# A change to a kernel

A Trainium2 kernel in Tile. Each change is traced through the code before it is run; then its result is given, and at the end why.

## The kernel

This version passes the check below.

~~~python
import math
from contextlib import ExitStack
from itertools import chain
import concourse.bass as bass
import concourse.tile as tile
from concourse import mybir
from concourse.masks import make_identity
from concourse._compat import with_exitstack
F32 = mybir.dt.float32
AF = mybir.ActivationFunctionType
ALU = mybir.AluOpType
AX = mybir.AxisListType
PSUM = bass.MemoryType.PSUM
P = 128
EPS = 1e-5
CLIP_K = 54
LOWEST = -3.4e38
@with_exitstack
def decoder_layer(
    ctx: ExitStack,
    tc: tile.TileContext,
    x: bass.AP,
    xT: bass.AP,
    mem: bass.AP,
    memT: bass.AP,
    wqk: bass.AP,
    wqk_s: bass.AP,
    bqkv: bass.AP,
    wv: bass.AP,
    wv_s: bass.AP,
    wo: bass.AP,
    wo_s: bass.AP,
    bo: bass.AP,
    xwq: bass.AP,
    xwo: bass.AP,
    wgu: bass.AP,
    wdn: bass.AP,
    out: bass.AP,
):
    nc = tc.nc
    B, S, D = x.shape
    M = mem.shape[1]
    H = wqk.shape[0]
    KD = D // P
    NT = S // P
    NK = M // P
    NI = wgu.shape[0]
    BLK = 32
    NB = P // BLK
    GH = 4
    GW = GH * P
    NG = H // GH
    HK, HS, HD = KD // 2, S // 2, D // 2
    HSCALE = 1.0 / math.sqrt(P)
    const = ctx.enter_context(tc.tile_pool(name="const", bufs=1))
    small = ctx.enter_context(tc.tile_pool(name="small", bufs=6))
    sb = ctx.enter_context(tc.tile_pool(name="sb", bufs=1))
    ps = ctx.enter_context(tc.tile_pool(name="ps", bufs=2, space=PSUM))
    def bank(tag, name):
        return ps.tile([P, 512], F32, tag=tag, name=name)
    def double(name, shape=(2, 512)):
        return ps.tile([P, *shape], F32, tag="z", name=name)
    def place(tag, shape, name):
        return sb.tile([P, *shape], F32, tag=tag, name=name)
    ident = const.tile([P, P], F32, name="ident")
    make_identity(nc, ident)
    eps = const.tile([P, 1], F32, name="eps")
    nc.vector.memset(eps, EPS)
    bqkv_sb = const.tile([P, 3 * H + 4], F32, name="bqkv_sb")
    bq_sb, bk_sb, bv_sb = (bqkv_sb[:, n * H : (n + 1) * H] for n in range(3))
    cs = bqkv_sb[:, 3 * H :]
    coef = const.tile([P, 1], F32, name="coef")
    ALEFT = lambda a, c: {1: a[0], 2: a[1], 3: c[3], 4: a[3], 5: c[0], 6: c[1], 7: c[2]}
    BRIGHT = lambda b, c: {1: b[0], 2: b[2], 3: b[3], 4: c[3], 5: c[0], 6: c[1], 7: c[2]}
    def combine_a(eng, a, c):
        a00, a01, a10, a11 = a
        c = [c[:, n] for n in range(4)]
        eng.tensor_tensor(c[0], a10, a11, ALU.add)
        eng.tensor_tensor(c[1], c[0], a00, ALU.subtract)
        eng.tensor_tensor(c[2], a00, a10, ALU.subtract)
        eng.tensor_tensor(c[3], a01, c[1], ALU.subtract)
        return ALEFT(a, c)
    def combine_b(eng, b, c):
        b00, b01, b10, b11 = b
        c = [c[:, n] for n in range(4)]
        eng.tensor_tensor(c[0], b01, b00, ALU.subtract)
        eng.tensor_tensor(c[1], b11, c[0], ALU.subtract)
        eng.tensor_tensor(c[2], b11, b01, ALU.subtract)
        eng.tensor_tensor(c[3], b10, c[1], ALU.subtract)
        return BRIGHT(b, c)
    def blocks(w):
        k, n = w.shape[1] // 2, w.shape[2] // 2
        return w[:, :k, :n], w[:, :k, n:], w[:, k:, :n], w[:, k:, n:]
    def blocks_t(w):
        a00, a10, a01, a11 = blocks(w)
        return a00, a01, a10, a11
    def blocks_pair(w):
        k = w.shape[1] // 2
        return w[:, :k, 0, :], w[:, k:, 0, :], w[:, :k, 1, :], w[:, k:, 1, :]
    def sums_a(eng, a, c, steps):
        for n, w in enumerate(steps):
            a00, a01, a10, a11 = (f[:, w] for f in a)
            eng.tensor_tensor(c[0][n], a10, a11, ALU.add)
            eng.tensor_tensor(c[1][n], c[0][n], a00, ALU.subtract)
            yield
            eng.tensor_tensor(a10, a00, a10, ALU.subtract)
            eng.tensor_tensor(c[2][n], a01, c[1][n], ALU.subtract)
            yield
    def sums_b(eng, b, c):
        b00, b01, b10, b11 = b
        eng.tensor_tensor(c[0], b01, b00, ALU.subtract)
        eng.tensor_tensor(c[1], b11, c[0], ALU.subtract)
        eng.tensor_tensor(b01, b11, b01, ALU.subtract)
        eng.tensor_tensor(c[2], b10, c[1], ALU.subtract)
        return BRIGHT(b, (c[0], c[1], b01, c[2]))
    def chunks(f):
        return f if isinstance(f, list) else [f[:, k, :] for k in range(f.shape[1])]
    open_product = []
    seven_count = [0]
    def close():
        if open_product:
            open_product.pop()()
    def seven(name, stat, mov, cols, on_second, on_first, bias=(0.0, 0.0), late=False):
        n = seven_count[0] % 2
        seven_count[0] += 1
        r = bank("r", f"r{name}")[:, :HS]
        z = double(f"z{name}", (4, HS))
        u = place(f"u{n}", (3, HS), f"u{name}")
        def product(i, o, start=True):
            left, right = chunks(stat[i]), chunks(mov[i])
            for k in range(len(left)):
                nc.tensor.matmul(
                    o,
                    left[k][:, cols],
                    right[k],
                    start=start and k == 0,
                    stop=k == len(left) - 1,
                    skip_group_check=not start,
                )
        def keep(i, at):
            nc.scalar.activation(u[:, i, :], r, AF.Identity, bias=at)
        if late:
            product(2, z[:, 1, :])
        product(1, r)
        keep(0, bias[0])
        if not late:
            product(2, z[:, 1, :])
        product(5, z[:, 2, :])
        product(6, r, False)
        keep(1, bias[0])
        close()
        product(7, r, False)
        keep(2, bias[1])
        product(4, z[:, 0, :])
        on_second(z[:, 0::2, :], u[:, 2:3, :].to_broadcast([P, 2, HS]))
        def rest():
            product(3, z[:, 2, :], False)
            on_first(z[:, 1:3, :], u[:, 0:2, :])
        open_product.append(rest)
    res, rb, xts, xcs = {}, {}, {}, {}
    def load_xT(b):
        xt = place(f"xT{b}", (KD, S), f"x0T{b}")
        for n in range(2):
            nc.sync.dma_start(
                out=xt[:, n * HK : (n + 1) * HK, :],
                in_=xT[b, n * HD : (n + 1) * HD, :].rearrange("(k p) s -> p k s", p=P),
            )
        xts[b] = xt
    def combine_x(eng, b, name):
        xcs[b] = combine_b(eng, blocks(xts[b]), place(f"xc{b}", (4, HK, HS), f"{name}c{b}"))
    def load_residual():
        bo_sb = place("mt", (D,), "bo_sb")
        nc.sync.dma_start(out=bo_sb, in_=bo.to_broadcast([P, D]))
        for b in range(B):
            rb[b] = place(f"res{b}", (NT, D), f"res{b}")
            nc.sync.dma_start(out=rb[b], in_=x[b].rearrange("(t p) d -> p t d", p=P))
            for t in range(NT):
                res[b, t] = rb[b][:, t, :]
                nc.gpsimd.tensor_tensor(res[b, t], res[b, t], bo_sb, ALU.add)
    def load_const():
        nc.sync.dma_start(out=bqkv_sb, in_=bqkv)
    def coefficient():
        alpha = const.tile([P, 1], F32, name="alpha")
        nc.scalar.activation(alpha, cs[:, 2:3], AF.Exp, scale=-1.0)
        tau = const.tile([P, 1], F32, name="tau")
        nc.scalar.activation(tau, cs[:, 3:4], AF.Exp)
        beta = const.tile([P, 1], F32, name="beta")
        nc.vector.tensor_scalar_add(alpha, alpha, 1.0)
        nc.vector.reciprocal(alpha, alpha)
        nc.vector.tensor_mul(coef, alpha, cs[:, 0:1])
        nc.vector.tensor_scalar(beta, alpha, -1.0, 1.0, ALU.mult, ALU.add)
        nc.vector.tensor_mul(beta, beta, cs[:, 1:2])
        nc.vector.tensor_add(coef, coef, beta)
        nc.vector.tensor_scalar_mul(coef, coef, D**-0.5)
        nc.vector.tensor_mul(coef, coef, tau)
    def transpose_tokens(b, name):
        xt = place(f"xT{b}", (KD, S), f"{name}{b}")
        pts2 = [double(f"{name}ps{b}_{n}") for n in range(HK)]
        pt = [pts2[k // 2][:, k % 2, :] for k in range(KD)]
        for t in range(NT):
            for k in range(KD):
                nc.tensor.transpose(
                    pt[k][:, t * P : (t + 1) * P], res[b, t][:, k * P : (k + 1) * P], ident
                )
        for k in range(KD):
            if k % 2:
                nc.scalar.copy(xt[:, k, :], pt[k])
            else:
                nc.vector.tensor_copy(xt[:, k, :], pt[k])
        xts[b] = xt
    def turn(tiles, kc, tmps, dests, order=None):
        tg = NT // len(tmps)
        for g, tmp in zip(order or range(len(tmps)), tmps):
            for n in range(tg):
                nc.vector.transpose(
                    tmp[:, :, :, n, :].rearrange("p n k c -> p k n c"),
                    tiles[g * tg + n].rearrange("p (k n a) -> p k n a", n=NB, a=BLK),
                )
            for i in range(NB):
                for n in range(NB):
                    nc.sync.dma_start(
                        out=dests[i][n * BLK : (n + 1) * BLK, g, :, :],
                        in_=tmp[i * BLK : (i + 1) * BLK, n, :, :, :].rearrange("a k t c -> a k (t c)"),
                    )
            yield
    def turn_x(b, tmp, tag, name):
        xt = place(tag, (NB, KD, P), f"{name}{b}")
        for _ in turn(
            [res[b, t] for t in range(NT)],
            KD,
            [place(tmp, (NB, KD, NT, BLK), f"{name}t{b}")],
            [xt[:, i : i + 1, :, :] for i in range(NB)],
        ):
            pass
        xts[b] = xt
    def combine_turned(eng, b, tag, name):
        x4 = [
            xts[b][:, 2 * h : 2 * h + 2, k * HK : (k + 1) * HK, :].rearrange("p i k c -> p k i c")
            for k in range(2)
            for h in range(2)
        ]
        xcs[b] = combine_b(eng, x4, place(tag, (4, HK, 2, P), f"{name}c{b}"))
    def in_order(a):
        return a.rearrange("p (t i c) -> p i t c", t=NT, i=NB)
    def turned(a):
        return a.rearrange("p (i t c) -> p i t c", t=NT, i=NB)
    def layernorm(b, name):
        mv = small.tile([P, NT, 2], F32, tag="mv", name=f"mv{name}{b}")
        for t in range(NT):
            st = small.tile([P, 6], F32, tag="st", name=f"st{name}{b}_{t}")
            nc.vector.bn_stats(st, res[b, t])
            nc.vector.bn_aggr(mv[:, t, :], st)
        sd = small.tile([P, NT], F32, tag="sd", name=f"sd{name}{b}")
        nc.scalar.activation(sd, mv[:, :, 1], AF.Sqrt, bias=eps)
        nc.vector.reciprocal(sd, sd)
        nb = small.tile([P, NT], F32, tag="nb", name=f"nb{name}{b}")
        nc.vector.scalar_tensor_tensor(nb, mv[:, :, 0], -1.0, sd, ALU.mult, ALU.mult)
        for t in range(NT):
            r = res[b, t]
            nc.scalar.activation(
                r, r, AF.Identity, bias=nb[:, t : t + 1], scale=sd[:, t : t + 1]
            )
    half_m = M // 2
    mems, memTs, xw, qts, sts, ats = {}, {}, {}, {}, {}, {}
    def load_memT(b):
        if b == 0:
            mt = place("mt", (KD, M), "memT0")
            nc.sync.dma_start(out=mt, in_=memT[b].rearrange("(k p) m -> p k m", p=P))
            memTs[b] = [mt[:, :HK, :], mt[:, HK:, :]]
        else:
            memTs[b] = []
            for n in range(2):
                mt = place(f"tq{n}", (HK, M), f"memT1_{n}")
                nc.sync.dma_start(
                    out=mt,
                    in_=memT[b, n * HD : (n + 1) * HD, :].rearrange("(k p) m -> p k m", p=P),
                )
                memTs[b].append(mt)
    def load_mem(b):
        if b == 0:
            mt = place("mt", (NK, D), "mem0")
            nc.sync.dma_start(out=mt, in_=mem[b].rearrange("(k p) f -> p k f", p=P))
            mems[b] = [mt[:, : NK // 2, :], mt[:, NK // 2 :, :]]
        else:
            mems[b] = []
            for n in range(2):
                mt = place(f"pt{n}", (NK // 2, D), f"mem1_{n}")
                nc.sync.dma_start(
                    out=mt,
                    in_=mem[b, n * half_m : (n + 1) * half_m, :].rearrange("(k p) f -> p k f", p=P),
                )
                mems[b].append(mt)
    def load_xw(name, w, tag, b=0):
        xw[name] = place(tag, (KD, D), f"{name}{b}")
        nc.sync.dma_start(out=xw[name], in_=w.rearrange("(k p) f -> p k f", p=P))
    def xquery(b, is_turned=True):
        qt = place(f"xc{b}", (KD, S), f"qt{b}")
        for m in range(KD):
            pq = bank("r", f"xq{b}_{m}")
            for k in range(KD):
                nc.tensor.matmul(
                    pq,
                    xw["wq"][:, k, m * P : (m + 1) * P],
                    xts[b][:, :, k, :] if is_turned else xts[b][:, k, :],
                    start=(k == 0),
                    stop=(k == KD - 1),
                )
            if is_turned:
                nc.scalar.copy(in_order(qt[:, m, :]), turned(pq))
            else:
                nc.scalar.copy(qt[:, m, :], pq)
        qts[b] = qt
    def put(dst, z, u, is_turned=True):
        if not is_turned:
            nc.vector.tensor_add(dst.rearrange("p (h s) -> p h s", h=2), z, u)
            return
        o = in_order(dst)
        for h in range(2):
            nc.vector.tensor_add(
                o[:, 2 * h : 2 * h + 2],
                *(f[:, h, :].rearrange("p (i t c) -> p i t c", t=NT, i=NB // 2) for f in (z, u)),
            )
    def seven_xquery(b, w_tag, q_tag, c_tags):
        w = xw["wq"]
        for k in range(KD):
            nc.scalar.activation(w[:, k, :], w[:, k, :], AF.Copy, scale=coef)
        wc = combine_a(nc.gpsimd, blocks_t(w), place(w_tag, (4, HK, HD), f"wqc{b}"))
        qt = place(q_tag, (KD, S), f"qt{b}")
        q4 = blocks_t(qt)
        c12 = place(c_tags[0], (2, HK, HS), f"qc{b}_12")
        c4 = place(c_tags[1], (HK, HS), f"qc{b}_4")
        for m in range(HK):
            def second(z, u, m=m):
                put(qt[:, HK + m, :], z, u)
            def first(z, u, m=m):
                put(qt[:, m, :], z, u)
                c = [c12[:, 0, m : m + 1]], [c12[:, 1, m : m + 1]], [c4[:, m : m + 1]]
                for _ in sums_a(nc.vector, q4, c, [slice(m, m + 1)]):
                    pass
            seven(f"xq{b}_{m}", wc, xcs[b], slice(m * P, (m + 1) * P), second, first)
        close()
        qts[b] = ALEFT(q4, (c12[:, 0], c12[:, 1], q4[2], c4))
    def combine_memT(b, tags):
        mts = []
        t4 = place(tags[2], (2, HK, HS), f"mT{b}_4")
        for n in range(2):
            g = slice(n * S, (n + 1) * S)
            b4 = [f[:, :, g][:, :, h] for f in memTs[b] for h in (slice(0, HS), slice(HS, S))]
            t12 = place(tags[n], (2, HK, HS), f"mT{b}_{n}")
            mts.append(sums_b(nc.gpsimd, b4, (t12[:, 0], t12[:, 1], t4[:, n])))
        memTs[b] = mts
    def seven_xscores(b):
        for s in range(NT // 2):
            for n in range(2):
                def add(z, u, s=s, n=n, h=1):
                    o = sts[b, 2 * h + s][:, n * S : (n + 1) * S]
                    put(o, z, u, False)
                seven(
                    f"xs{b}_{s}_{n}",
                    qts[b],
                    memTs[b][n],
                    slice(s * P, (s + 1) * P),
                    add,
                    lambda z, u, add=add: add(z, u, h=0),
                    late=s == 0 and n == 0,
                )
        close()
    def score_tiles(b, tags):
        t = 0
        for tag, n in tags:
            sti = place(tag, (n, M), f"s{b}_{t}")
            for k in range(n):
                sts[b, t] = sti[:, k, :]
                t += 1
    def xscores(b, t):
        s = sts[b, t]
        sc = double(f"xs{b}_{t}", (M,))
        for half in range(2):
            cols = slice(half * half_m, (half + 1) * half_m)
            for k in range(KD):
                nc.tensor.matmul(
                    sc[:, cols],
                    qts[b][:, k, t * P : (t + 1) * P],
                    memTs[b][k // HK][:, k % HK, cols],
                    start=(k == 0),
                    stop=(k == KD - 1),
                )
            nc.scalar.activation(s[:, cols], sc[:, cols], AF.Copy, scale=coef)
    def clip(b, t, tag):
        s = sts[b, t]
        top = small.tile([P, 8], F32, tag="top", name=f"top{b}_{t}")
        nc.vector.max(top, s)
        mx = small.tile([P, 1], F32, tag="mx", name=f"mx{b}_{t}")
        nc.vector.tensor_scalar_mul(mx, top[:, 0:1], -1.0)
        work = place(tag, (M,), f"work{b}_{t}")
        src = s
        for r in range((CLIP_K - 1) // 8):
            nc.vector.match_replace(work, top, src, LOWEST)
            src = work
            top = small.tile([P, 8], F32, tag="top", name=f"top{b}_{t}_{r}")
            nc.vector.max(top, work)
            yield
        at = (CLIP_K - 1) % 8
        e = work
        nc.scalar.activation(e, s, AF.Exp, bias=mx)
        sm = small.tile([P, 1], F32, tag="xsm", name=f"xsm{b}_{t}")
        nc.vector.scalar_tensor_tensor(
            s, s, top[:, at : at + 1], e, ALU.is_ge, ALU.mult, accum_out=sm
        )
        nc.vector.reciprocal(sm, sm)
        nc.scalar.activation(s, s, AF.Copy, scale=sm)
        yield
    def clips(b, tags):
        for n, t in enumerate(range(NT) if b == 0 else (0, 2, 1, 3)):
            yield from clip(b, t, tags[n % len(tags)])
    def turn_weights(b, tmps, tags):
        tg = NT // len(tmps)
        at = [
            place(tag, (NB // 2 * len(tmps), NK, tg * BLK), f"at{b}_{n}")
            for n, tag in enumerate(tags)
        ]
        ats[b] = [
            a[:, :, k : k + NK // 2, :].rearrange("p i k c -> p k i c")
            for k in (0, NK // 2)
            for a in at
        ]
        dests = [at[i // 2][:, i % 2 * len(tmps) : (i % 2 + 1) * len(tmps), :, :] for i in range(NB)]
        shaped = (place(tag, (NB, NK, tg, BLK), f"att{b}_{n}") for n, tag in enumerate(tmps))
        yield from turn([sts[b, t] for t in range(NT)], NK, list(shaped), dests, (0, 2, 1, 3))
    def transpose_weights(b, tags):
        at = []
        for k in range(NK):
            if k % (NK // 2) == 0:
                ath = place(tags[k // (NK // 2)], (NK // 2, S), f"at{b}_{k}")
                at.append(ath)
            if k % 2 == 0:
                trs = double(f"atr{b}_{k}")
            tr = trs[:, k % 2, :]
            for t in range(NT):
                nc.tensor.transpose(
                    tr[:, t * P : (t + 1) * P], sts[b, t][:, k * P : (k + 1) * P], ident
                )
            nc.scalar.copy(ath[:, k % (NK // 2), :], tr)
        ats[b] = [a[:, :, h] for a in at for h in (slice(0, HS), slice(HS, S))]
    def combine_mem(b, tags):
        hk = NK // 2
        a4 = [f[:, :, h] for f in mems[b] for h in (slice(0, HD), slice(HD, D))]
        a4 = a4[0], a4[2], a4[1], a4[3]
        c1, c2 = (place(tags[n], (hk, HD), f"mc{b}_{n}") for n in range(2))
        c4 = [place(tag, (hk // 2, HD), f"mc{b}_{tag}") for tag in tags[2:]] if len(tags) > 3 else None
        if c4 is None:
            t = place(tags[2], (hk, HD), f"mc{b}_2")
            c4 = [t[:, : hk // 2], t[:, hk // 2 :]]
        steps = [slice(k, k + 2) for k in range(0, hk, 2)]
        mems[b] = ALEFT(a4, (c1, c2, a4[2], [c[:, k] for c in c4 for k in range(hk // 2)]))
        yield from sums_a(
            nc.gpsimd, a4, ([c1[:, w] for w in steps], [c2[:, w] for w in steps], c4), steps
        )
    def combine_at(b, tags):
        shape = (NK // 2, HS) if b == 0 else (NK // 2, NT * 2, BLK)
        c = [place(tag, shape, f"atc{b}_{n}") for n, tag in enumerate(tags)]
        ats[b] = sums_b(nc.vector, ats[b], c)
    def xattend(b, ot_tags):
        oth = [place(tag, (2, S), f"xo{b}_{n}") for n, tag in enumerate(ot_tags)]
        ot = [t[:, n, :] for t in oth for n in range(2)]
        for m in range(HK):
            seven(
                f"xav{b}_{m}",
                mems[b],
                ats[b],
                slice(m * P, (m + 1) * P),
                lambda z, u, m=m: put(ot[HK + m], z, u, b == 1),
                lambda z, u, m=m: put(ot[m], z, u, b == 1),
            )
            yield
        close()
        for t in range(NT):
            po = bank("r", f"xpo{b}_{t}")
            for k in (0, 2, 3, 1):
                nc.tensor.matmul(
                    po,
                    ot[k][:, t * P : (t + 1) * P],
                    xw["wo"][:, k, :],
                    start=(k == 0),
                    stop=(k == 1),
                )
            nc.vector.tensor_add(res[b, t], po, res[b, t])
    phases = [(0, 0), (0, 1)] + [(g, b) for b in range(B) for g in range(1, NG)]
    units = [(g, b, j) for g, b in phases for j in range(GH)]
    half_way = (NG + 1) * GH
    last = len(phases) - 1
    def owner(p):
        return 0 if p == 1 else p
    def place_of_qk(u):
        return (u if u < GH else (u - GH) % 5) if u < half_way else (1, 2, 0)[(u - half_way) % 3]
    qkw, vw, ow, ks, qs, pts, vs, ots, raw = {}, {}, {}, {}, {}, {}, {}, {}, {}
    parts = {}
    scale_count = [0]
    def load(key, tag, shape, source, scales):
        w = place(tag, shape, "w" + key)
        nc.sync.dma_start(out=w, in_=source)
        raw[key] = (w, scales)
    def load_scales(key, n, queue):
        w, scales = raw[key]
        at, sv = scales[n]
        part = w if at is None else w[:, at, :]
        sct = place(f"sc{scale_count[0] % 3}", tuple(part.shape[1:]), f"s{key}_{n}")
        scale_count[0] += 1
        queue.dma_start(out=sct, in_=sv)
        parts[key, n] = (part, sct)
    def dequantise(eng, key, n=0):
        part, sct = parts.pop((key, n))
        k = part.shape[1] // 2
        for w in (slice(0, k), slice(k, None)) if eng is nc.gpsimd else (slice(None),):
            eng.tensor_tensor(part[:, w], part[:, w], sct[:, w], ALU.mult)
    def load_qk(u):
        g, b, j = units[u]
        h = g * GH + j
        load(f"qk{u}", f"wqk{place_of_qk(u)}", (KD, 2, P), wqk[h], [(None, wqk_s[h])])
    def load_v(p):
        g, b = phases[p]
        load(
            f"v{p}",
            "wv",
            (KD, GW),
            wv[:, g * GW : (g + 1) * GW].rearrange("(k p) f -> p k f", p=P),
            [(slice(n * HK, (n + 1) * HK), wv_s[g, n]) for n in range(2)],
        )
    def load_o(p):
        g, b = phases[p]
        load(
            f"o{p}",
            "v0" if p == last else "wo",
            (GH, D),
            wo[g * GW : (g + 1) * GW, :].rearrange("(k p) f -> p k f", p=P),
            [(slice(n * 2, (n + 1) * 2), wo_s[g, n]) for n in range(2)],
        )
    def combine_qk(eng, u):
        w = raw[f"qk{owner(u // GH) * GH + u % GH}"][0]
        qkw[u] = combine_a(eng, blocks_pair(w), place(f"wc{u % 2}", (4, HK, P), f"wc{u}"))
    def combine_v(eng, p):
        w = raw[f"v{owner(p)}"][0]
        vw[p] = combine_a(eng, blocks_t(w), place("cmb0", (4, HK, GW // 2), f"vc{p}"))
    def values(p):
        g, b = phases[p]
        wc = vw.pop(p)
        vt = place(f"v{p % 2}", (NT, GW), f"v{p}")
        vr = vt.rearrange("p (h s) (c f) -> p h s c f", h=2, c=2)
        for s in range(NT // 2):
            def second(z, u, s=s):
                nc.vector.tensor_add(vr[:, :, s, 1, :], z, u)
            def first(z, u, s=s):
                nc.vector.tensor_add(vr[:, :, s, 0, :], z, u)
            seven(f"v{p}_{s}", xcs[b], wc, slice(s * P, (s + 1) * P), second, first)
        vs[p] = vt
    def queries_keys(u):
        g, b, j = units[u]
        h = g * GH + j
        qt = place(f"q{u % 2}", (2, HS), f"q{u}")
        kt = place(f"k{u % 2}", (2, HS), f"k{u}")
        seven(
            f"qk{u}",
            qkw[u],
            xcs[b],
            slice(0, P),
            lambda z, c: nc.vector.tensor_add(kt, z, c),
            lambda z, c: nc.vector.tensor_add(qt, z, c),
            (bq_sb[:, h : h + 1], bk_sb[:, h : h + 1]),
        )
        qs[u], ks[u] = qt.rearrange("p n s -> p (n s)"), kt.rearrange("p n s -> p (n s)")
    def weights(u):
        q, k = qs.pop(u), ks.pop(u)
        tq = place(f"tq{u % 2}", (NB, NT, NT, BLK), f"tq{u}")
        for t in range(NT):
            if t % 2 == 0:
                scs = double(f"sc{u}_{t}")
                nms = small.tile([P, 2], F32, tag="nm", name=f"nm{u}_{t}")
                for n in range(2):
                    nc.tensor.matmul(
                        scs[:, n, :],
                        q[:, (t + n) * P : (t + n + 1) * P],
                        k,
                        start=True,
                        stop=True,
                    )
                nc.vector.reduce_max(nms, scs, axis=AX.X, negate=True)
                nc.scalar.mul(nms, nms, HSCALE)
            pr = place(f"p{t}", (S,), f"p{u}_{t}")
            sm = small.tile([P, 1], F32, tag="sm", name=f"sm{u}_{t}")
            nc.scalar.activation(
                pr,
                scs[:, t % 2, :],
                AF.Exp,
                bias=nms[:, t % 2 : t % 2 + 1],
                scale=HSCALE,
                accum_out=sm,
            )
            nc.vector.reciprocal(sm, sm)
            nc.scalar.activation(pr, pr, AF.Copy, scale=sm)
            nc.vector.transpose(
                tq[:, :, :, t, :].rearrange("p n k c -> p k n c"),
                pr.rearrange("p (k n a) -> p k n a", n=NB, a=BLK),
            )
        pt = place(f"pt{u % 2}", (NB, NT, P), f"pt{u}")
        for n in range(NB):
            for i in range(NB):
                nc.sync.dma_start(
                    out=pt[n * BLK : (n + 1) * BLK, i, :, :],
                    in_=tq[i * BLK : (i + 1) * BLK, n, :, :, :].rearrange("a k t c -> a k (t c)"),
                )
        pts[u] = pt
    def attend(u):
        g, b, j = units[u]
        h = g * GH + j
        pt = pts.pop(u)
        av = bank("t", f"av{u}")
        for k in range(NT):
            nc.tensor.matmul(
                av,
                vs[u // GH][:, k, j * P : (j + 1) * P],
                pt[:, :, k, :],
                start=(k == 0),
                stop=(k == NT - 1),
            )
            if k == NT // 2 - 1:
                close()
        if j % 2 == 0:
            p = u // GH
            if p < last:
                ots[p, j // 2] = place(f"ot{j // 2}", (2, S), f"ot{u}")
            elif j == 0:
                pair = place("xc0", (2, 2, S), "ot_last")
                ots[p, 0], ots[p, 1] = pair[:, 0], pair[:, 1]
        nc.scalar.activation(
            in_order(ots[u // GH, j // 2][:, j % 2, :]),
            turned(av),
            AF.Identity,
            bias=bv_sb[:, h : h + 1],
        )
    def combine_o(eng, p):
        w = raw[f"o{p}"][0]
        ow[p] = combine_a(eng, blocks_t(w), place("wv" if p == last else "cmb1", (4, GH // 2, HD), f"oc{p}"))
    def project(p):
        g, b = phases[p]
        lo, hi = ots.pop((p, 0)), ots.pop((p, 1))
        oc = combine_b(
            nc.vector,
            (lo[:, :, :HS], lo[:, :, HS:], hi[:, :, :HS], hi[:, :, HS:]),
            place("cmb0", (4, GH // 2, HS), f"otc{p}"),
        )
        rr = rb[b].rearrange("p (h s) (c f) -> p h s c f", h=2, c=2)
        for s in range(NT // 2):
            def add(z, u, s=s, c=1):
                o = rr[:, :, s, c, :]
                if g == NG - 1:
                    nc.vector.tensor_add(o, o, u)
                nc.vector.tensor_add(o, z, o)
                if g < NG - 1:
                    nc.gpsimd.tensor_tensor(o, o, u, ALU.add)
            seven(
                f"o{p}_{s}",
                oc,
                ow[owner(p)],
                slice(s * P, (s + 1) * P),
                add,
                lambda z, u, add=add: add(z, u, c=0),
            )
        close()
    load_qk(0)
    load_scales("qk0", 0, nc.scalar)
    load_xT(0)
    load_const()
    load_qk(1)
    load_scales("qk1", 0, nc.sync)
    load_v(0)
    load_scales("v0", 0, nc.sync)
    dequantise(nc.vector, "qk0")
    combine_x(nc.vector, 0, "x0")
    combine_qk(nc.vector, 0)
    load_scales("v0", 1, nc.sync)
    coefficient()
    dequantise(nc.vector, "qk1")
    combine_qk(nc.gpsimd, 1)
    dequantise(nc.vector, "v0", 0)
    dequantise(nc.vector, "v0", 1)
    combine_v(nc.gpsimd, 0)
    queries_keys(0)
    queries_keys(1)
    weights(0)
    values(0)
    close()
    weights(1)
    load_qk(2)
    load_scales("qk2", 0, nc.sync)
    load_qk(3)
    load_scales("qk3", 0, nc.sync)
    load_xT(1)
    load_residual()
    dequantise(nc.gpsimd, "qk2")
    combine_qk(nc.gpsimd, 2)
    dequantise(nc.gpsimd, "qk3")
    load_o(0)
    load_scales("o0", 0, nc.sync)
    load_scales("o0", 1, nc.sync)
    dequantise(nc.gpsimd, "o0", 0)
    dequantise(nc.gpsimd, "o0", 1)
    combine_o(nc.gpsimd, 0)
    due = {}
    for p in range(2, len(phases)):
        for j in range(GH):
            due.setdefault(p * GH + j - 1, []).append((f"qk{p * GH + j}", 0))
        for n in range(2):
            due.setdefault(p * GH - 3 + n, []).append((f"v{p}", n))
            due.setdefault((p * GH + 3 if p < last else p * GH + 2) + n, []).append((f"o{p}", n))
    search0 = clips(0, ("work",))
    def step(n):
        for _ in range(n):
            next(search0, None)
    lag = 2
    for i in range(len(units)):
        g, b, j = units[i]
        u = i + lag
        if u < len(units):
            gu, bu, ju = units[u]
            if ju == 0:
                values(u // GH)
            queries_keys(u)
            for key, n in due.get(u, []):
                dequantise(nc.gpsimd, key, n)
                if key == f"qk{u + 1}":
                    combine_qk(nc.gpsimd, u + 1)
                    if ju == GH - 1:
                        combine_v(nc.gpsimd, (u + 1) // GH)
                if key[0] == "o" and n == 1:
                    combine_o(nc.gpsimd, int(key[1:]))
            if i == half_way + 1:
                transpose_tokens(0, "x1T")
                xquery(0, False)
            if u + 1 < 2 * GH:
                combine_qk(nc.gpsimd, u + 1)
                if u + 1 == GH:
                    combine_v(nc.gpsimd, 1)
        p = i // GH
        if j == 0 and 0 < p < last:
            project(p - 1)
            if p > 1:
                load_o(p)
        if i == len(units) - 2:
            project(last - 1)
            load_xw("wo", xwo, "wo")
        attend(i)
        if i > half_way + 1:
            step(1)
        if u < len(units):
            weights(u)
            if i == last * GH - 1:
                load_o(last)
            if 2 * GH <= u + 3 < len(units):
                load_qk(u + 3)
            if ju == 0 and 1 < u // GH + 1 < len(phases):
                load_v(u // GH + 1)
            for key, n in due.get(u + 1, []):
                load_scales(key, n, nc.sync)
        if i == 0:
            combine_x(nc.vector, 1, "x0")
        if i == 2 * GH:
            load_memT(0)
        if i == half_way:
            load_xw("wq", xwq, "cmb0")
            layernorm(0, "a")
        if i == half_way + 1:
            score_tiles(0, (("wqk3", 1), ("wqk4", 1), ("xT0", 2)))
        if half_way < i <= half_way + NT:
            xscores(0, i - half_way - 1)
        if i == half_way + NT + 1:
            load_mem(0)
        if i > half_way + 1:
            step(2)
        if i == len(units) - 2:
            for _ in search0:
                pass
            free_sc = [f"sc{(scale_count[0] + n) % 3}" for n in range(3)]
            for _ in combine_mem(0, ("wqk2", *free_sc[:2])):
                pass
            transpose_weights(0, ("xT1", "xc1"))
    load_memT(1)
    combine_at(0, (free_sc[2], "work", "ot0"))
    attended = xattend(0, ("wqk0", "wqk1"))
    next(attended)
    project(last)
    layernorm(1, "a")
    turn_x(1, "v0", "v1", "x1T")
    combine_turned(nc.vector, 1, "v0", "x1")
    load_xw("wq", xwq, "wv", 1)
    load_mem(1)
    for _ in attended:
        pass
    combine_memT(1, ("wqk3", "wqk4", "ot1"))
    NH = NI // 2
    NQ = NH // 2
    wdns = {}
    def load_wdn(b, half):
        t = place("mt", (NH, D), f"wdn{b}_{half}")
        rows = wdn[half * NH * P : (half + 1) * NH * P, :]
        nc.sync.dma_start(out=t, in_=rows.rearrange("(i p) f -> p i f", p=P))
        wdns[b, half] = t
    def combine_wdn(b, half):
        a00, a01, a10, a11 = blocks_t(wdns[b, half])
        c = []
        for n in range(2):
            tag = ("cmb", "tq")[b + half > 0]
            two = place(f"{tag}{n}", (2, NQ, HD), f"dc{b}_{half}_{n}")
            c += [two[:, 0], two[:, 1]]
        wdns[b, half] = ALEFT((a00, a01, a10, a11), c)
        for k in range(0, NQ, 2):
            w = slice(k, k + 2)
            nc.gpsimd.tensor_tensor(c[0][:, w], a10[:, w], a11[:, w], ALU.add)
            nc.gpsimd.tensor_tensor(c[1][:, w], c[0][:, w], a00[:, w], ALU.subtract)
            yield
            nc.gpsimd.tensor_tensor(c[2][:, w], a00[:, w], a10[:, w], ALU.subtract)
            nc.gpsimd.tensor_tensor(c[3][:, w], a01[:, w], c[1][:, w], ALU.subtract)
            yield
    def up(b, half, eng, search=iter(()), between=iter(())):
        hs, c = [], []
        for tag, n in (("wv", NQ), ("wqk3", NQ // 2), ("wqk4", NQ // 2)):
            t = place(tag, (n, S), f"h{b}_{half}_{len(hs)}")
            hs += [t[:, i, :] for i in range(n)]
        for tag in (("xT1", "xc1"), ("cmb0", "cmb1"))[b]:
            two = place(tag, (2, NQ, HS), f"hc{b}_{half}_{len(c)}")
            c += [two[:, 0], two[:, 1]]
        lo, hi = hs[:NQ], hs[NQ:]
        parts4 = [[h[:, cols] for h in hh] for hh in (lo, hi) for cols in (slice(0, HS), slice(HS, S))]
        b00, b01, b10, b11 = parts4
        sums = []
        def combine_h(n):
            k = n % NQ
            if n < NQ:
                eng.tensor_tensor(c[0][:, k], b01[k], b00[k], ALU.subtract)
            else:
                eng.tensor_tensor(c[1][:, k], b11[k], c[0][:, k], ALU.subtract)
                eng.tensor_tensor(c[2][:, k], b11[k], b01[k], ALU.subtract)
                eng.tensor_tensor(c[3][:, k], b10[k], c[1][:, k], ALU.subtract)
        for n in range(NH):
            i = half * NH + n
            wt = place(("sc0", "sc1", "wqk1", "wqk2")[n % (3 + b)], (KD, 2, P), f"wgu{i}_{b}")
            nc.sync.dma_start(out=wt, in_=wgu[i])
            wc = combine_a(
                nc.gpsimd,
                blocks_pair(wt),
                place(("wc0", "wc1", "wqk0")[n % 3], (4, HK, P), f"wc{i}_{b}"),
            )
            ut = place(f"k{n % 2}", (2, HS), f"ut{i}_{b}")
            def second(z, u, ut=ut):
                nc.vector.tensor_add(ut, z, u)
                if sums:
                    sums.pop()()
            def first(z, u, i=i, n=n, ut=ut, ht=hs[n]):
                gt = place(f"q{n % 2}", (2, HS), f"gt{i}_{b}")
                nc.vector.tensor_add(gt, z, u)
                sg = place(f"p{n % 2}", (2, HS), f"sg{i}_{b}")
                nc.scalar.activation(sg, gt, AF.Silu)
                nc.vector.tensor_mul(
                    in_order(ht),
                    turned(ut.rearrange("p n s -> p (n s)")),
                    turned(sg.rearrange("p n s -> p (n s)")),
                )
                sums.append(lambda: combine_h(n))
            seven(f"gu{i}_{b}", wc, xcs[b], slice(0, P), second, first)
            for _ in range(2):
                next(search, None)
            if n > 1:
                next(between, None)
        close()
        sums.pop()()
        return BRIGHT(parts4, c)
    def down(b, half, hc, last_one=False):
        rr = rb[b].rearrange("p (h s) (c f) -> p h s c f", h=2, c=2)
        for s in range(NT // 2):
            def add(z, u, s=s, c=1):
                o = rr[:, :, s, c, :]
                if last_one:
                    nc.vector.tensor_add(o, o, u)
                    nc.vector.tensor_add(o, z, o)
                else:
                    nc.vector.tensor_add(o, z, o)
                    nc.gpsimd.tensor_tensor(o, o, u, ALU.add)
            seven(
                f"pd{b}_{half}_{s}",
                hc,
                wdns[b, half],
                slice(s * P, (s + 1) * P),
                add,
                lambda z, u, add=add: add(z, u, c=0),
            )
    def finish(b):
        for t in (2, 0, 3, 1):
            r = res[b, t]
            st = small.tile([P, 6], F32, tag="st", name=f"stc{b}_{t}")
            nc.vector.bn_stats(st, r)
            mv = small.tile([P, 2], F32, tag="mvc", name=f"mvc{b}_{t}")
            nc.vector.bn_aggr(mv, st)
            sd = small.tile([P, 1], F32, tag="sdc", name=f"sdc{b}_{t}")
            nc.scalar.activation(sd, mv[:, 1:2], AF.Sqrt, bias=eps)
            nc.vector.reciprocal(sd, sd)
            nc.vector.tensor_scalar(r, r, mv[:, 0:1], sd, ALU.subtract, ALU.mult)
            nc.sync.dma_start(out=out[b, t * P : (t + 1) * P, :], in_=r)
    load_wdn(0, 0)
    layernorm(0, "b")
    turn_x(0, "xc0", "xT0", "x2T")
    combine_turned(nc.vector, 0, "xc0", "x2")
    seven_xquery(1, "xT1", "xc1", ("sc1", "p3"))
    score_tiles(1, (("v0", 2), ("v1", 2)))
    seven_xscores(1)
    for _ in combine_wdn(0, 0):
        pass
    search1 = clips(1, ("work",))
    hc = up(0, 0, nc.vector, search1, combine_mem(1, ("wqk2", "sc2", "p2", "p3")))
    down(0, 0, hc)
    load_wdn(0, 1)
    search1 = chain(search1, turn_weights(1, ("ot0", "ot1", "ot0", "ot1"), ("cmb0", "cmb1")))
    hc = up(0, 1, nc.vector, search1, combine_wdn(0, 1))
    for _ in search1:
        pass
    combine_at(1, ("v0", "v1", "work"))
    for _ in xattend(1, ("ot0", "ot1")):
        pass
    layernorm(1, "b")
    turn_x(1, "v0", "v1", "x2T")
    combine_turned(nc.vector, 1, "v0", "x2")
    down(0, 1, hc)
    close()
    finish(0)
    load_wdn(1, 0)
    hc = up(1, 0, nc.vector, between=combine_wdn(1, 0))
    down(1, 0, hc)
    load_wdn(1, 1)
    hc = up(1, 1, nc.vector, between=combine_wdn(1, 1))
    down(1, 1, hc, True)
    close()
    finish(1)
def kernel(**inputs):
    import numpy as np
    import concourse.bacc as bacc
    from concourse.bass_utils import run_bass_kernel_spmd
    a = {n: np.asarray(v) for n, v in inputs.items()}
    D = a["x"].shape[-1]
    wgu = a["L0_ffn_w_gate_up"]
    NI = wgu.shape[0] // (2 * P)
    lay = {
        "x": a["x"],
        "xT": a["x"].transpose(0, 2, 1),
        "mem": a["ctx_2048"],
        "memT": a["ctx_2048"].transpose(0, 2, 1),
    }
    def rows(n):
        return np.repeat(a[n], 32, axis=0)
    qk = np.stack([a[f"L0_attn_w{n}_codes"] for n in "qk"], 1)
    qk_s = np.stack([rows(f"L0_attn_w{n}_scales") for n in "qk"], 1)
    lay["wqk"] = qk.reshape(D // P, P, 2, -1, P).transpose(3, 1, 0, 2, 4)
    lay["wqk_s"] = qk_s.reshape(D // P, P, 2, -1, P).transpose(3, 1, 0, 2, 4)
    scalars = ("beta_q", "beta_k", "gate", "log_tau")
    lay["bqkv"] = np.concatenate(
        [a[f"L0_attn_b{n}"].reshape(-1, P).T for n in "qkv"]
        + [np.tile(a[f"L0_xattn_{n}"].reshape(1, 1), (P, 1)) for n in scalars],
        1,
    )
    lay["bo"] = a["L0_attn_bo"].reshape(1, -1)
    for n in "vo":
        lay[f"w{n}"] = a[f"L0_attn_w{n}_codes"]
    v_s = rows("L0_attn_wv_scales").reshape(2, D // P // 2, P, -1, 4 * P)
    lay["wv_s"] = v_s.transpose(3, 0, 2, 1, 4)
    o_s = rows("L0_attn_wo_scales").reshape(-1, 2, 2, P, D)
    lay["wo_s"] = o_s.transpose(0, 1, 3, 2, 4)
    lay["xwq"] = a["L0_xattn_W_qkv"][:D].T
    lay["xwo"] = a["L0_xattn_W_o"].T
    lay["wgu"] = wgu.reshape(2, NI, P, D // P, P).transpose(1, 4, 3, 0, 2)
    lay["wdn"] = a["L0_ffn_w_down"].T
    nc = bacc.Bacc(
        "TRN2", target_bir_lowering=False, num_devices=1, dynamic_dma_scratch_size=1024
    )
    arrays, args = {}, []
    names = ["x", "xT", "mem", "memT", "wqk", "wqk_s", "bqkv", "wv", "wv_s", "wo", "wo_s", "bo"]
    names += ["xwq", "xwo", "wgu", "wdn"]
    for n in names:
        v = lay[n]
        v = np.ascontiguousarray(v)
        arrays[f"in_{n}"] = v
        args.append(
            nc.dram_tensor(f"in_{n}", v.shape, mybir.dt.from_np(v.dtype), kind="ExternalInput").ap()
        )
    args.append(nc.dram_tensor("out_0", a["x"].shape, F32, kind="ExternalOutput").ap())
    with tile.TileContext(nc) as tc:
        decoder_layer(tc, *args)
    r = run_bass_kernel_spmd(nc, [arrays], core_ids=[0])
    return r.results[0]["out_0"]
~~~

## The check

Each version is built for the chip and then run in the instruction-level simulator with its race detector on. The run must end, and the outputs must be finite and agree with the reference within bounds. A version can fail by a data race, a semaphore race, a deadlock, NaN or inf, wrong values, a read of memory that it has not written, or a refusal by the build. The simulator fills memory that was never written with NaN and refuses most reads of bytes that still belong to an earlier tile. Tile gives a tile its slot at its first write; tiles of one tag take their slots in the order in which the code first writes them, while other ready work may be reordered; a deadlock over slots is found when the kernel is built.

## Change 1, to the kernel above

~~~diff
--- before.py
+++ after.py
@@ -208,9 +208,9 @@
             else:
                 nc.vector.tensor_copy(xt[:, k, :], pt[k])
         xts[b] = xt
-    def turn(tiles, kc, tmps, dests, order=None):
+    def turn(tiles, kc, tmps, dests):
         tg = NT // len(tmps)
-        for g, tmp in zip(order or range(len(tmps)), tmps):
+        for g, tmp in enumerate(tmps):
             for n in range(tg):
                 nc.vector.transpose(
                     tmp[:, :, :, n, :].rearrange("p n k c -> p k n c"),
@@ -413,7 +413,7 @@
     def clips(b, tags):
         for n, t in enumerate(range(NT) if b == 0 else (0, 2, 1, 3)):
             yield from clip(b, t, tags[n % len(tags)])
-    def turn_weights(b, tmps, tags):
+    def turn_weights(b, tmps, tags, c_tags):
         tg = NT // len(tmps)
         at = [
             place(tag, (NB // 2 * len(tmps), NK, tg * BLK), f"at{b}_{n}")
@@ -426,7 +426,15 @@
         ]
         dests = [at[i // 2][:, i % 2 * len(tmps) : (i % 2 + 1) * len(tmps), :, :] for i in range(NB)]
         shaped = (place(tag, (NB, NK, tg, BLK), f"att{b}_{n}") for n, tag in enumerate(tmps))
-        yield from turn([sts[b, t] for t in range(NT)], NK, list(shaped), dests, (0, 2, 1, 3))
+        b4, c = ats[b], []
+        for t, _ in enumerate(turn([sts[b, t] for t in range(NT)], NK, list(shaped), dests)):
+            yield
+            if t == 1:
+                two = place(c_tags[0], (2, NK // 2, NT * 2, BLK), f"atc{b}")
+                c = [two[:, 0], two[:, 1], place(c_tags[1], (NK // 2, NT * 2, BLK), f"atc{b}_4")]
+            for g in (0, 1) if t == 1 else (t,) if t > 1 else ():
+                sums_b(nc.vector, *([f[:, :, g::NT, :] for f in fs] for fs in (b4, c)))
+        ats[b] = BRIGHT(b4, (c[0], c[1], b4[1], c[2]))
     def transpose_weights(b, tags):
         at = []
         for k in range(NK):
@@ -457,8 +465,7 @@
             nc.gpsimd, a4, ([c1[:, w] for w in steps], [c2[:, w] for w in steps], c4), steps
         )
     def combine_at(b, tags):
-        shape = (NK // 2, HS) if b == 0 else (NK // 2, NT * 2, BLK)
-        c = [place(tag, shape, f"atc{b}_{n}") for n, tag in enumerate(tags)]
+        c = [place(tag, (NK // 2, HS), f"atc{b}_{n}") for n, tag in enumerate(tags)]
         ats[b] = sums_b(nc.vector, ats[b], c)
     def xattend(b, ot_tags):
         oth = [place(tag, (2, S), f"xo{b}_{n}") for n, tag in enumerate(ot_tags)]
@@ -917,11 +924,10 @@
     hc = up(0, 0, nc.vector, search1, combine_mem(1, ("wqk2", "sc2", "p2", "p3")))
     down(0, 0, hc)
     load_wdn(0, 1)
-    search1 = chain(search1, turn_weights(1, ("ot0", "ot1", "ot0", "ot1"), ("cmb0", "cmb1")))
+    search1 = chain(search1, turn_weights(1, ("ot0", "ot1", "ot0", "ot1"), ("cmb0", "cmb1"), ("v0", "work")))
     hc = up(0, 1, nc.vector, search1, combine_wdn(0, 1))
     for _ in search1:
         pass
-    combine_at(1, ("v0", "v1", "work"))
     for _ in xattend(1, ("ot0", "ot1")):
         pass
     layernorm(1, "b")
~~~

### Trace

1. The hunks in order:
   - `turn` loses `order`. Its group index now comes from `enumerate(tmps)`.
   - `turn_weights` gains `c_tags`. It consumes `turn` one group at a time, places `atc1` and `atc1_4`, and issues the sums for each token group.
   - `combine_at` keeps only the `(NK // 2, HS)` shape.
   - The call site passes `("v0", "work")`, and `combine_at(1, ...)` is removed. Tag `v1` is no longer used for sums.

2. Sizes. `double(..., (M,))` shares tag `z` with tiles of 2x512 floats, and `half_m` columns make one matmul, so M = 1024 and NK = 8. S = D = 512, giving KD = NT = NB = 4 and HS = 256. In `turn_weights` there are four tmps, so tg = 1. Each `att` tile is 4x8x1x32 floats, 4 KiB. Each `at` tile is (8, 8, 32), 8 KiB, in `cmb0` and `cmb1`.

3. `turn` without `order`. The other caller is `turn_x`, with one tmp and g = 0 both before and after. In `turn_weights` group g still reads `tiles[g * tg + n]`, that is `sts[1, g]`, and writes `dests[i][..., g, :, :]`. The destination is tied to g, not to processing position, so going from 0, 2, 1, 3 to 0, 1, 2, 3 changes no placement. Do the clips (order 0, 2, 1, 3) finish first? `chain(search1, turn_weights(...))` starts the second generator only after the clips are exhausted, so every weight tile is already scaled in program order.

4. Which elements belong to group g? `dests[i]` is `at[i // 2]` at rows `i % 2 * 4` to `+4`, so group g lands in rows g and g + 4. `ats[1]` holds views [P, k 4, i 8, c 32]. The slice `g::NT` selects {0,4}, {1,5}, {2,6}, {3,7}. This is exactly what the 16 DMAs of group g fill, over all four 32-partition ranges n and all eight k values. No row of another group is read.

5. Generator timing. Clips give 7 yields per tile (6 rounds plus one), 28 in total. The `wv` tile (NQ, S) beside the 16 KiB `mt` tile indicates NH = 8, which the printed shapes suggest rather than state. Then `up(0, 0)` takes 16 steps and `up(0, 1)` has 16 for the remaining 12:
   - Step 13: turn g=0, yield.
   - Step 14: t=0 does nothing; turn g=1, yield.
   - Step 15: t=1 places the tiles and sums g=0 and g=1; turn g=2, yield.
   - Step 16: sums g=2; turn g=3, yield.
   - The drain loop sums g=3 and sets `ats[1]`.

   A different NH only shifts these points, since `for _ in search1: pass` still drains everything before `xattend(1, ...)`.

6. Slot of `atc1` in `v0`. The prior tile there is the score tile holding `sts[1, 0]` and `sts[1, 1]`. Its last readers are the vector transposes of g=0 and g=1. The first write to `two` is the c[0] sum at t == 1, after both in program order. With the old order, tile 1 would still have been unread at that point; the new order removes that. Size: (2, 4, 8, 32) is 2048 floats, 8 KiB, equal to the score tile and to the `(NT, GW)` values tile. No growth.

7. Slot of `atc1_4` in `work`: (4, 8, 32) is 4 KiB, the same as `(M,)`. The last `work` tile is that of clip t=3, whose last reader is the `scalar_tensor_tensor` with `e`. That precedes any turn, and no clip follows. This wait points backwards only.

8. Could slots form a cycle? `att` tiles in `ot0` and `ot1`: the third is first written after the DMAs of the first were issued, and those DMAs need only `at` in `cmb0`/`cmb1`. The `cmb` tiles previously held `dc0_0`, read by `down(0, 0)`. Its last open product is closed by the first `seven` of `up(0, 1)`, long before step 13. The new sums wait for DMAs traced earlier. All waits go to earlier instructions. Later, `turn_x(1, "v0", "v1", "x2T")` writes `v0` after `xattend(1)` has read the sums, and `v1` was freed by the transposes of g=2 and g=3.

9. Sums by value. `sums_b` receives four sliced views and three sliced results: c0 = b01-b00, c1 = b11-c0, b01 = b11-b01 in place, c2 = b10-c1. The groups are disjoint, so b01 of each group is overwritten once, after its c0. The returned mapping is discarded, and `BRIGHT(b4, (c[0], c[1], b4[1], c[2]))` rebuilds the same mapping over whole tiles. Key 7 is the altered b01 and key 4 is c[2]. All four g are written before any matmul reads them.

10. Python scoping. `c` starts as `[]` and is rebound at t == 1, before the first sum. The starred generator is consumed at once, so g is current. The conditional gives (0, 1), then (2,), then (3,), and () for t = 0. `two[:, 0]` is 4-D, matching `f[:, :, g::NT, :]`.

11. Operand legality. The input view has free dims k step 32 count 4, i step 1024 count 2, c step 1 count 32: three free dims. The whole-tile form had three as well, with i step 256 count 8. The step fits 16 bits. Results have k step 256, i step 128, c step 1. All start at partition 0, so no quadrant mismatch arises. A stepped slice with a nonzero start must count ceil((8-g)/4) = 2. Slicing code is not printed, but the `slice` meaning gives 2.

12. DMA against sums. DMAs of g=2 write rows 2 and 6 while the sums of g=0 and g=1 read and rewrite rows 0, 4, 1, 5: different bytes. If Tile judges them overlapping it adds an ordering to an earlier instruction, which is harmless. The matmuls of `xattend` read b01 and c after the vector writes, an edge Tile records on those tiles.

13. `combine_at` now serves only b = 0, whose shape branch is the one retained. `seven` takes `chunks` of the 4-D views, giving [P, 8, 32] = 256 columns as before. The output `put(..., b == 1)` sees the same i order.

14. Forecast: no fault was found. The riskiest access is the first write of `two` into `v0`, closed by `if t == 1` together with the in-order `enumerate(tmps)`. The remaining doubt is in strided slicing and overlap tracking. A pass is expected.

Verdict before the run: it passes the check (chance of passing: 90 in 100).

### Result

The version passed the check. It also gave the right result on a Trainium2 chip.

## Why change 1 passed

A near version deadlocked:

~~~text
DeadlockException: Deadlock detected!
Tile atc1_0_5608 (needed by I-5665, InstTensorTensor from kernel.py::111) is waiting for a slot of tag 'sc2' of pool 'sb' (bufs=1); all of that tag's slots are held by mc1_1_4960.
Tile wdn1_0_5988 (needed by I-5989, InstDMACopy from kernel.py::815) is waiting for a slot of tag 'mt' of pool 'sb' (bufs=1); all of that tag's slots are held by wdn0_1_5276.
Tile wgu6_1_6209 (needed by I-6210, InstDMACopy from kernel.py::856) is waiting for a slot of tag 'wqk1' of pool 'sb' (bufs=1); all of that tag's slots are held by wgu2_1_6057.
[cut]
~~~

From that version to this one:

~~~diff
--- before.py
+++ after.py
@@ -209,7 +209,7 @@
                 nc.vector.tensor_copy(xt[:, k, :], pt[k])
         xts[b] = xt
-    def turn(tiles, kc, tmps, dests, order=None):
+    def turn(tiles, kc, tmps, dests):
         tg = NT // len(tmps)
-        for g, tmp in zip(order or range(len(tmps)), tmps):
+        for g, tmp in enumerate(tmps):
             for n in range(tg):
                 nc.vector.transpose(
@@ -427,15 +427,12 @@
         dests = [at[i // 2][:, i % 2 * len(tmps) : (i % 2 + 1) * len(tmps), :, :] for i in range(NB)]
         shaped = (place(tag, (NB, NK, tg, BLK), f"att{b}_{n}") for n, tag in enumerate(tmps))
-        order = (0, 2, 1, 3)
-        b4, c, before = ats[b], None, None
-        for t, _ in zip(order, turn([sts[b, t] for t in range(NT)], NK, list(shaped), dests, order)):
-            if before is None:
-                c = [place(tag, (NK // 2, NT * 2, BLK), f"atc{b}_{n}") for n, tag in enumerate(c_tags)]
-            else:
-                yield
-                sums_b(nc.vector, *([f[:, :, before::NT, :] for f in fs] for fs in (b4, c)))
-            before = t
+        b4, c = ats[b], []
+        for t, _ in enumerate(turn([sts[b, t] for t in range(NT)], NK, list(shaped), dests)):
             yield
-        sums_b(nc.vector, *([f[:, :, before::NT, :] for f in fs] for fs in (b4, c)))
+            if t == 1:
+                two = place(c_tags[0], (2, NK // 2, NT * 2, BLK), f"atc{b}")
+                c = [two[:, 0], two[:, 1], place(c_tags[1], (NK // 2, NT * 2, BLK), f"atc{b}_4")]
+            for g in (0, 1) if t == 1 else (t,) if t > 1 else ():
+                sums_b(nc.vector, *([f[:, :, g::NT, :] for f in fs] for fs in (b4, c)))
         ats[b] = BRIGHT(b4, (c[0], c[1], b4[1], c[2]))
     def transpose_weights(b, tags):
@@ -928,5 +925,5 @@
     down(0, 0, hc)
     load_wdn(0, 1)
-    search1 = chain(search1, turn_weights(1, ("ot0", "ot1", "ot0", "ot1"), ("cmb0", "cmb1"), ("sc2", "work", "wqk2")))
+    search1 = chain(search1, turn_weights(1, ("ot0", "ot1", "ot0", "ot1"), ("cmb0", "cmb1"), ("v0", "work")))
     hc = up(0, 1, nc.vector, search1, combine_wdn(0, 1))
     for _ in search1:
~~~

The easiest place to break is the slot that the early sums take while `xattend(1, ...)` is still to come.

The near version passed `("sc2", "work", "wqk2")`. But `combine_mem(1, ("wqk2", "sc2", "p2", "p3"))` had put `mc1_0` in `wqk2` and `mc1_1` in `sc2`, and `xattend(1, ...)` reads both as its stationary operand. Its matmuls also need the sums. So `atc1_0` waited for `mc1_1`, and the readers of `mc1_1` came later and needed `atc1_0`. The message's first line names that pair. `atc1_2` also had to wait in `wqk2`, for the readers of `mc1_0`; no printed line of the cut message shows it. The `mt` and `wqk1` lines likely follow from the first wait.

This version uses `("v0", "work")`. `v0` holds `sts[1, 0]` and `sts[1, 1]`, last read by the transposes of groups 0 and 1. `enumerate(tmps)` makes those the first two groups, and `if t == 1` delays the first write of `two` until both are issued. `work` is free after the last clip. With order 0, 2, 1, 3, `v0` would stay live until the third group.

The deciding rule, from the stated check and the message: with `bufs=1`, a tile's first write must not wait on a reader that depends on that write. The sums are also complete: `g::NT` picks rows g and g + 4, exactly those group g fills, and the drain loop ends before `xattend`.

The trace in hindsight. The forecast was right. Step 6 decided it: the first write into `v0` follows the last transposes of tiles 0 and 1. Steps 4, 5 and 9 close coverage of the sums, and step 8 rules out a slot cycle.

NH = 8 in step 5, and S = D = 512 and M = 1024 in step 2, are inferred, since the input shapes are not printed; step 5 notes that another NH only moves the trips. The slicing code is also left out, and the pass settles the doubt of steps 11 and 14 about stepped slices in this build. The trace did not note that `mc1_0` and `mc1_1` are live at this point, but the new tags avoid both.

To carry over. When a sum is moved ahead of its consumer into a reused `bufs=1` tag, list the tile now in that tag and its last reader. That reader must not need the sum itself, and the processing order of tiles sharing a slot decides when it is free.
